# A change to a kernel

A Trainium2 kernel in raw Bass for eight cores. Each change is traced through the code before it is run; then its result is given, and at the end why.

## The inputs

From the reference program:

~~~python
kernel_name = 'mk_recurrent_d1_jaxref_2048_2eecd5'
~~~

The reference program's inputs, by name, type and shape, before any split over the cores:

~~~text
L0_attn_x: float32 [8, 2048, 2048]
L0_attn_cache_k: float32 [2, 4096, 4, 1, 128]
L0_attn_cache_v: float32 [2, 4096, 4, 1, 128]
L0_attn_wqkv: float32 [3072, 2048]
L0_attn_wo: float32 [2048, 2048]
L0_attn_norm_w: float32 [2048]
L0_ffn_w_gate: float32 [8192, 2048]
L0_ffn_w_up: float32 [8192, 2048]
L0_ffn_w_down: float32 [2048, 8192]
L0_ffn_ln_weight: float32 [8192]
~~~

## The kernel

This version passes the check below. Parts that the changes do not touch are left out, as marked.

~~~python
from contextlib import ExitStack
import numpy as np
import ml_dtypes
import concourse.bass as bass
import concourse.mybir as mybir
from concourse.bass_utils import run_bass_kernel_spmd
F32 = mybir.dt.float32
BF16 = mybir.dt.bfloat16
I16 = mybir.dt.int16
F16 = mybir.dt.float16
F8 = mybir.dt.float8e4
ALU = mybir.AluOpType
ACT = mybir.ActivationFunctionType
AX = mybir.AxisListType
NCORES = 8
S = 2048
D = 2048
DQK = 3072
DI = 8192
HD = 128
NH = 16
NKV = 4
NT = S // 128
NF = D // 128
NI = DI // 128
NB = DI // 512
NQD = NB * 8
INV127 = float(np.float32(1.0) / np.float32(127.0))
SCALE = float(np.float32(1.0) / np.sqrt(np.float64(HD)).astype(np.float32))
TPI = 2 * np.pi
# ... lines 31 to 35 left out
HPI2 = float(np.float32(np.pi / 2 - np.float64(np.float32(np.pi / 2))))
SINMAX = 3.141592502593994
NEL = float(D * DI)
UNITS = [(t, m) for m in (0, 1) for t in range(4)] + [(t, m) for t in (4, 5) for m in (0, 1)]
UNITS += [(t, m) for m in range(2, 6) for t in range(6)] + [(t, m) for t in range(6, 14) for m in range(6)]
UNITS += [(14, 0), (15, 0)] + [(t, m) for t in (14, 15) for m in range(1, 6)]
OORDER = ((0, 1, 2, 3), (2, 3, 0, 1), (0, 1, 2, 3), (2, 3, 0, 1))
OLOADS = [(qb, o) for qb in range(4) for o in OORDER[qb][0 if qb == 0 else 2:]]
OLOAD = {(qb, o): max(i for i, (z, n) in enumerate(OLOADS) if n == o and z <= qb) for qb in range(4) for o in range(4)}
def qkv_schedule():
    seq = [("A", 0), ("V", 0), ("B", 0), ("C", 0), ("X", 0), ("mm", 0), ("A", 1), ("V", 1), ("tab",),
           ("B", 1), ("C", 1), ("X", 1), ("mm", 1), ("A", 2), ("V", 2), ("B", 2), ("C", 2), ("X", 2), ("mm", 2),
           ("A", 3), ("V", 3), ("B", 3), ("C", 3), ("X", 3)]
    start = {3: 4, 5: 5} | {27 + 6 * k: 6 + k for k in range(8)} | {73: 14, 77: 15}
    k = 0
    for i in range(3, len(UNITS) + 3):
        if i < len(UNITS):
            seq.append(("mm", i))
        for back, what in ((7, "XS"), (3, "C"), (3, "X"), (2, "B"), (1, "V"), (0, "A")):
            if i - back in start:
                seq.append((what, start[i - back]))
        if i == 6:
            seq += [("XS", t) for t in range(4)]
        if i == 3:
            seq.append(("rope", 0))
        if i - 2 < len(UNITS):
            seq.append(("rope", i - 2))
        if i - 3 >= 0 and UNITS[i - 3][1] < 5:
            seq.append(("tp", i - 3))
        if i % 2 == 0 and 36 <= i < 96:
            seq.append(("piece", k))
            k += 1
    return seq, k
def att_schedule(k):
    seq = [("sc", 0)]
    slots = {0: [("onA", 0)], 1: [("onB", 0), ("onA", 1)], 2: [("ot", 0), ("onB", 1), ("onA", 2)],
             3: [("ot", 1), ("onB", 2), ("onA", 3)], 4: [("ot", 2), ("onB", 3)], 5: [("ot", 3)]}
# ... lines 73 to 94 left out
QKV, NPQ = qkv_schedule()
ATT = att_schedule(NPQ)
def summed(k):
    odd = sum(i % 2 for i in range(NPQ, k + 1))
    return ("pcv", odd) if k >= NPQ and k % 2 else ("pc", k + 1 - odd)
def fills_before(hh):
    qb, h = divmod(hh, NH)
    return sum(NH * (2 * b + 2) for b in range(qb)) + h * (2 * qb + 2)
def unit_evictions(i):
    return sum(UNITS[n][1] < 5 for n in range(i + 1)), sum(UNITS[n][1] == 5 for n in range(i + 1))
MADE = {}
# ... lines 106 to 111 left out
def quad_pieces(q):
    nb, p = divmod(q, 8)
    out = [("w", nb + 1, i // 4, i % 4) for i in (2 * p, 2 * p + 1)] if nb + 1 < NB else []
    if q < 55:
        out += [("s", i) for i in range(q * 128 // 55, (q + 1) * 128 // 55)]
    elif 56 <= q < 120:
        out += [("d", i) for i in (2 * q - 112, 2 * q - 111)]
    return out
def part(q, i):
    return [p for p in quad_pieces(q) if (p[0] == "w") == (i == 0)] if 0 <= q < NQD else []
FIRST = [("w", 0, i // 4, i % 4) for i in range(16)]
PIECES = FIRST + [p for q in range(NQD) for p in quad_pieces(q)]
PNO = {p: n for n, p in enumerate(PIECES)}
CNO = {p: n for n, p in enumerate(p for p in PIECES if p[0] != "s")}
def pieces_done(n):
    return sum(p[0] != "s" for p in PIECES[:n]), sum(p[0] == "s" for p in PIECES[:n])
def stored(last, i):
    return sum(n % 8 == i for n in range(1, unit_evictions(last)[0] + 1))
class Sem:
    def __init__(self, handle):
        self.h = handle
        self.n = 0
class Chain:
    def __init__(self, eng, own):
        self.eng, self.own, self.last = eng, own, None
    def wait(self):
        if self.last is not None:
            self.eng.wait_ge(self.last.h, self.last.n)
    def done(self, inst, sem=None):
        sem = sem or self.own
        inst.then_inc(sem.h, 1)
        sem.n += 1
        self.last = sem
SEMS = (
    "dve act c_ident c_neg c_norm c_freq c_tpos red sin tab vset "
    "x_in0 x_in1 xs var rr spb xi xb xT0 xT1 xf_st wq_in0 wq_in1 wq_in2 wq_in3 wq_in4 wq_in5 mm evq evv rot kT_in0 kT_in1 kT_in2 "
    "rq_st0 rq_st1 rq_st2 rq_st3 rq_st4 rq_st5 rq_st6 rq_st7 "
    "pc_in0 pc_in1 pc pcv qh_in0 qh_in1 qh_in2 scm ex pvm pve osq ovar orr oxi oq oT0 oT1 wo_in0 wo_in1 wom woe "
    "sa_st0 sa_st1 sa_st2 sa_st3 wsum wtm wsc "
    "xa_in0 xa_in1 xa_in2 xa_in3 xa_in4 xa_in5 xa_in6 xa_in7 asum fp_in0 fp_in1 fp_in2 fp_in3 ci tern t1 t2 t3 t4 "
    "prod cp1 cp2 cp3 si0 si1 g0 u1 u0 hprod hsq hln h_st0 h_st1 h_st2 lnw_in0 lnw_in1 "
    "dsum dtot dtm dwsc d8 d8_st0 d8_st1 "
    "hvar hrr hsp dw_in0 dw_in1 dw_in2 dw_in3 dw_in4 dw_in5 dw_in6 dw_in7 dw_in8 hr_in hb hT0 hT1 dm gsil "
    "xr_in0 xr_in1 sa_in0 sa_in1 osum out_st0 out_st1"
).split()
KT, VT, WP = 0, 16384, 32896
XT, XF, XI, RQ, RT, CT, ST, XD = 49280, 147584, 172160, 180352, 188544, 192640, 196736, 200832
WQ = [0] + [65664 + i * 16384 for i in range(5)]
TMP = 131200
QH, PR, OB, QOF, WO, OI, SQ, SAS, NRM = 49280, 61568, 94336, 127104, 143488, 176256, 184448, 188544, 200704
QO = [180352, 192640]
XA = [49280 + p * 14336 for p in range(3)] + [94336 + p * 14336 for p in range(5)]
WB = [0, 166016]
FP = [WP, WP + 4096, WP + 8192, WP + 12288]
HS, SG0, D8, CI, SB, LNW, SG1 = 28672, 31744, 92288, 194688, 198784, 204928, 206976
DWO = [49280 + f * 2048 for f in range(21)] + [94336 + f * 2048 for f in range(35)] + [
    166016 + f * 2048 for f in range(8)]
HF = [0, 182400]
HB, HI, HR, XR, SA, GO = 16384, 24576, WP, 198784, 202880, 204928
DBANKS = [(0, 2), (4, 6), (1, 3), (5, 7)]
ARENA = 208064
EARLY = 204928
def build_program():
    nc = bass.Bass("TRN2", target_bir_lowering=False)
    def dram(name, shape, dt, kind):
        return nc.dram_tensor(name, shape, dt, kind=kind).ap()
# ... lines 178 to 199 left out
    def small(name, cols, dt=F32):
        return nc.alloc_sbuf_tensor(name, [128, cols], dt).ap()
    ident = small("ident", 128, BF16)
# ... lines 203 to 211 left out
    def st(name, i):
        return stat[name][:, i:i + 1]
    arena = nc.alloc_sbuf_tensor("arena", [128, ARENA // 2], BF16)
    places = {}
    def at(name, off, cols, dt):
        key = (name, off, cols)
        if key not in places:
            a = arena.ap()[:, off // 2:off // 2 + cols * (4 if dt == F32 else 1 if dt == F8 else 2) // 2]
            places[key] = a if dt == BF16 else a.bitcast(dt)
        return places[key]
# ... lines 222 to 227 left out
    def kT(g, c):
        return at("kT", KT + (g * S + c * 128) * 2, 128, BF16)
    def vdst(t):
        return at("v", VT + t * 1032, 516, BF16).rearrange("p (g n) -> p g n", n=129)[:, :, 0:128]
    def v129(c, g):
        return at("v", VT + c * 1032 + g * 258, 129, BF16)
    def wp(k):
        return at("wp", WP + (k % 2) * 8192, 2048, F32)
    def fp(k):
        return at("fp", FP[k % 4], 1024, F32)
    def xt(t):
        return at("xt", XT + (t % 2) * 8192, 2048, F32)
    def xf(t, f):
        return at("xf", XF + (t % 6) * 4096 + f * 256, 128, BF16)
    def xb(t, dt=BF16):
        return at("xbt" if dt == BF16 else "xi", XI + (t % 2) * 4096, 2048, dt)
    def wq(m, f):
        return at("wq", WQ[m] + f * 1024, 512, BF16)
    def rq(i):
        return at("rq", RQ + (i % 8) * 1024, 512, BF16)
    def prob(hh, c, c0, n):
        return at("pr", PR + (hh % 2) * 16384 + c * 1024 + c0 * 2, n, BF16)
    def ob(qb, j, n=2048):
        return at("ob", OB + (qb % 2) * 16384 + j * 4096, n, BF16)
    def xa(p, i, f=0, n=128):
        return at("xa", XA[p] + i * 2048 + f * 256, n, BF16 if i < 3 else F16)
    def wb(nb, i, f=0, n=512):
        return at("wb", WB[nb % 2] + i * 4096 + f * 512, n, F8)
    def hs(k):
        return at("hs", HS + (k % 3) * 1024, 512, BF16)
    def ci(n):
        return at("ci", (HS if n < 16 else CI) + (n % 2) * 2048, 1024, I16)
    def sb(i):
        return at("sb", SB + i * 2048, 512, F32)
    def unit(k):
        q, i = divmod(k, 2)
        return q // 8, 2 * (q % 8) + 1 - i
    def dw(f, n):
        return at("dw", DWO[f] + n * 512, 512, F8)
    banks = [nc.alloc_psum_tensor(f"bank{i}", [128, 512], F32) if i >= 4 else None for i in range(8)]
    quad = nc.alloc_psum_tensor("quad", [128, 2048], F32)
    def bank(i, c0=0, n=512):
        return banks[i].ap()[:, c0:c0 + n] if i >= 4 else quad.ap()[:, i * 512 + c0:i * 512 + c0 + n]
    def wsrc(k):
        w, i = divmod(k, 64)
        return (wg_d, wu_d)[w][i // 4][:, (i % 4) * 2048:(i % 4 + 1) * 2048]
    def psrc(p):
        if p[0] == "w":
            _, nb, j, r = p
            return (wg_d, wu_d)[r % 2][nb][:, ((r // 2) * 4 + j) * 1024:((r // 2) * 4 + j + 1) * 1024]
        return wd_d[p[1] // 2][:, (p[1] % 2) * 1024:(p[1] % 2 + 1) * 1024]
    def sync_program(e, s):
        def load_x(t):
            e.dma_start(xt(t), x_d[t * 128:(t + 1) * 128, :]).then_inc(s[f"x_in{t % 2}"].h, 16)
        def load_piece(k):
            e.dma_start(wp(k), wsrc(k)).then_inc(s[f"pc_in{k % 2}"].h, 16)
        def load_q(k):
            qb, hg = divmod(k, 4)
            dst = at("qh", QH + (k % 3) * 4096, 2048, BF16).rearrange("p (h n) -> p h n", n=512)
            e.dma_start_transpose(dst, qk_d[qb * 512:(qb + 1) * 512, hg * 512:(hg + 1) * 512]).then_inc(
                s[f"qh_in{k % 3}"].h, 16)
        def load_k(i):
            last = max(n for n, (t, m) in enumerate(UNITS) if t < (4, 8, NT)[i])
            for j in range(8):
                e.wait_ge(s[f"rq_st{j}"].h, stored(last, j) * 16)
            t0, t1 = ((0, 4), (4, 8), (8, NT))[i]
            dst = at("kTall", KT, NKV * S, BF16).rearrange("p (h n) -> p h n", n=S)[:, :, t0 * 128:t1 * 128]
            e.dma_start_transpose(dst, qk_d[t0 * 128:t1 * 128, 2048:2560]).then_inc(s[f"kT_in{i}"].h, 16)
        def load_fp(n):
            if n >= 4:
                cis, sums = pieces_done(n - 3)
                e.wait_ge(s["ci"].h, cis)
                if sums:
                    e.wait_ge(s["dsum"].h, sums)
            e.dma_start(fp(n), psrc(PIECES[n])).then_inc(s[f"fp_in{n % 4}"].h, 16)
        def load_xa(p):
            for dst, src in ((xa(p, 0, 0, 2048), xf_d[2 * p]), (xa(p, 2, 0, 1024), xf_d[2 * p + 1][:, 1024:2048]),
                             (at("a21", XA[p] + 6 * 2048, 1024, BF16), xf_d[2 * p + 1][:, 0:1024])):
                e.dma_start(dst, src).then_inc(s[f"xa_in{p}"].h, 16)
        def load_dw(g):
            f0, f1 = 7 * g, 7 * g + (7 if g < 8 else 8)
            e.dma_start(at("dwg", DWO[f0], (f1 - f0) * D, F8).rearrange("p (f n) -> p f n", n=D),
                        dw_d[:, f0:f1, :]).then_inc(s[f"dw_in{g}"].h, 16)
        load_x(0)
        load_x(1)
        e.dma_start(ident, ident_d).then_inc(s["c_ident"].h, 16)
        e.dma_start(freq, bass.AP(freq_d.tensor, 0, [[0, 128], [1, 64]])).then_inc(s["c_freq"].h, 16)
        e.dma_start(tpos, tpos_d).then_inc(s["c_tpos"].h, 16)
        e.dma_start(neg, neg_d).then_inc(s["c_neg"].h, 16)
        load_piece(0)
        load_piece(1)
        for item in QKV:
            if item[0] == "B" and item[1] + 2 < NT:
                e.wait_ge(s["xi"].h, item[1] + 1)
                load_x(item[1] + 2)
            elif item[0] == "X":
                t = item[1]
                e.wait_ge(s["xb"].h, t + 1)
                if t >= 6:
                    e.wait_ge(s["mm"].h, max(i for i, u in enumerate(UNITS) if u[0] == t - 6) + 1)
                    e.wait_ge(s["xf_st"].h, (t - 5) * 16)
                e.dma_start_transpose(at("xft", XF + (t % 6) * 4096, 2048, BF16).rearrange("p (f n) -> p f n", n=128),
                                      xb(t)).then_inc(s[f"xT{t % 2}"].h, 16)
            elif item[0] == "XS":
                t = item[1]
                e.wait_ge(s[f"xT{t % 2}"].h, (t // 2 + 1) * 16)
                e.dma_start(xf_d[t], at("xft", XF + (t % 6) * 4096, 2048, BF16)).then_inc(s["xf_st"].h, 16)
            elif item[0] == "tp":
                i = item[1]
                t, m = UNITS[i]
                n = unit_evictions(i)[0]
                e.wait_ge(s["rot"].h, n)
                e.dma_start(qk_d[t * 128:(t + 1) * 128, m * 512:(m + 1) * 512], rq(n)).then_inc(
                    s[f"rq_st{n % 8}"].h, 16)
                if i == 87:
                    e.wait_ge(s["mm"].h, UNITS.index((15, 0)) + 1)
                    e.wait_ge(s["xi"].h, NT)
                    load_k(0)
                    for k in range(3):
                        load_q(k)
            elif item[0] == "piece":
                sem, count = summed(item[1])
                e.wait_ge(s[sem].h, count)
                load_piece(item[1] + 2)
        load_k(1)
        load_k(2)
        wo_n = 0
        for item in ATT:
            if item[0] == "pv" and item[1] % 4 == 3 and item[1] // 4 + 3 < 16:
                k = item[1] // 4
                e.wait_ge(s["scm"].h, fills_before(4 * k + 4))
                load_q(k + 3)
            elif item[0] == "piece":
                sem, count = summed(item[1])
                e.wait_ge(s[sem].h, count)
                if item[1] + 2 < 128:
                    load_piece(item[1] + 2)
                elif item[1] == 127:
                    for n in range(4):
                        load_fp(n)
            elif item[0] == "ot":
# ... lines 369 to 371 left out
                if j == 0:
                    e.wait_ge(s["mm"].h, len(UNITS))
                    if qb > 0:
                        e.wait_ge(s["wom"].h, 16 * qb)
                e.dma_start_transpose(at("qoft", QOF + j * 4096, 2048, BF16).rearrange("p (f n) -> p f n", n=128),
                                      at("qot", QO[n % 2], D, BF16)).then_inc(s[f"oT{n % 2}"].h, 16)
            elif item[0] == "wo":
# ... lines 379 to 384 left out
                if wo_n == 49:
                    e.wait_ge(s["xf_st"].h, NT * 16)
                    e.wait_ge(s["pvm"].h, 128)
                    e.wait_ge(s["pve"].h, 128)
# ... lines 389 to 398 left out
        for q in range(NQD + 2):
# ... lines 400 to 422 left out
            if q == 123:
                e.wait_ge(s["ci"].h, len(CNO))
                for i in range(3):
                    e.wait_ge(s[f"h_st{i}"].h, ((241 - i) // 3 + 1) * 16)
# ... lines 427 to 434 left out
        e.wait_ge(s["hsq"].h, NB * NT)
        e.wait_ge(s["prod"].h, len(MADE))
        load_h(e, s, 1)
        for t in range(NT):
# ... lines 439 to 447 left out
    def store_h(e, s, k):
        nb, t = unit(k)
        e.wait_ge(s["hln"].h, k + 1)
        e.dma_start(h_d[t][:, nb * 512:(nb + 1) * 512], hs(k)).then_inc(s[f"h_st{k % 3}"].h, 16)
    def load_h(e, s, t):
        if t > 0:
            e.wait_ge(s["hb"].h, 4 * t)
        e.dma_start(at("hr", HR, DI, BF16), h_d[t]).then_inc(s["hr_in"].h, 16)
    def transpose_h(e, s, n):
        t, q = divmod(n, 4)
        e.wait_ge(s["hb"].h, n + 1)
        if q == 0 and t >= 2:
            e.wait_ge(s["dm"].h, 2 * (t - 1))
        e.dma_start_transpose(at("hfq", HF[t % 2] + q * 4096, 2048, BF16).rearrange("p (f n) -> p f n", n=128),
                              at("hbq", HB + (n % 2) * 4096, 2048, BF16)).then_inc(s[f"hT{n % 2}"].h, 16)
# ... lines 463 to 479 left out
    def gpsimd_program(e, s):
        for m in range(6):
            if m == 5:
                e.wait_ge(s["tab"].h, 1)
            dst = at("wqb", WQ[m], NF * 512, BF16).rearrange("p (c n) -> p c n", n=512)
            for hf in range(2):
                e.dma_start(dst[:, hf * 8:hf * 8 + 8, :],
                            wqkvT_d[hf * 1024:(hf + 1) * 1024, m * 512:(m + 1) * 512].rearrange(
                                "(c p) n -> p c n", p=128)).then_inc(s[f"wq_in{m}"].h, 16)
        e.wait_ge(s["mm"].h, len(UNITS))
        e.wait_ge(s["evq"].h, unit_evictions(len(UNITS) - 1)[0])
        e.wait_ge(s["xf_st"].h, NT * 16)
        e.dma_start(at("nrm", NRM, D, BF16), bass.AP(normw_d.tensor, 0, [[0, 128], [1, D]])).then_inc(
            s["c_norm"].h, 16)
        for k, (qb, o) in enumerate(OLOADS):
            if k >= 2:
                e.wait_ge(s["wom"].h, max(16 * z + 4 * OORDER[z].index(n) for z, n in OLOAD if OLOAD[z, n] == k - 2) + 4)
            dst = at("wob", WO + (k % 2) * 16384, NF * 512, BF16).rearrange("p (c n) -> p c n", n=512)
            for hf in range(2):
# ... lines 499 to 503 left out
        def load_lnw(nb):
            if nb >= 2:
                e.wait_ge(s["hln"].h, (nb - 1) * NT)
            e.dma_start(at("lnw", LNW + (nb % 2) * 1024, 512, BF16),
                        bass.AP(lnw_d.tensor, nb * 512, [[0, 128], [1, 512]])).then_inc(s[f"lnw_in{nb % 2}"].h, 16)
        def differ(sem, nb, j, out, a, b):
            e.tensor_tensor(wb(nb, out, 2 * j, 1024), wb(nb, a, 2 * j, 1024), wb(nb, b, 2 * j, 1024),
                            ALU.subtract, saturate=False).then_inc(s[sem].h, 1)
        load_lnw(0)
        load_lnw(1)
        for q in range(1, NQD - 7):
# ... lines 515 to 526 left out
            else:
# ... lines 528 to 530 left out
                if j == 3:
                    e.wait_ge(s["t2"].h, 4 * nb + 4)
                    differ("t4", nb, 3, 6, 1, 4)
            if p == 4 and nb >= 2:
                load_lnw(nb)
    def tensor_program(e, s):
        def evicted(i):
            nq, nv = unit_evictions(i)
            if UNITS[i][1] < 5:
                e.wait_ge(s["evq"].h, nq)
            else:
                e.wait_ge(s["evv"].h, nv)
        for item in QKV:
            if item[0] == "mm":
                i = item[1]
                t, m = UNITS[i]
                e.wait_ge(s[f"wq_in{m}"].h, 32)
                e.wait_ge(s[f"xT{t % 2}"].h, (t // 2 + 1) * 16)
                if i >= 8:
                    evicted(i - 8)
                for f in range(NF):
                    mm = e.matmul(bank(i % 8), xf(t, f), wq(m, f), start=(f == 0), stop=(f == NF - 1))
                mm.then_inc(s["mm"].h, 1)
        e.wait_ge(s["c_neg"].h, 16)
        wo_n = 0
        for item in ATT:
            if item[0] == "sc":
                hh = item[1]
                qb, h = divmod(hh, NH)
                g, k = h // 4, hh // 4
                if h == 0:
# ... lines 562 to 565 left out
                for fill in range(2 * qb + 2):
# ... lines 567 to 569 left out
                    else:
                        evicted(88 + 2 * n)
                        evicted(89 + 2 * n)
                    for half in range(2):
                        c = fill * 2 + half
# ... lines 575 to 578 left out
                        else:
                            e.matmul(bank(dst, cc * 128, 512 - cc * 128), kT(g, c), qT[:, cc * 128:512],
                                     start=True, stop=True)
                            mm = e.matmul(bank(dst, cc * 128, 128), ident, neg, start=False, stop=True,
                                          skip_group_check=True)
                    mm.then_inc(s["scm"].h, 1)
            elif item[0] == "pv":
                hh = item[1]
# ... lines 587 to 589 left out
                for jp in range(2):
# ... lines 591 to 594 left out
                    for j in (2 * jp, 2 * jp + 1):
                        last = 4 * qb + j
                        for c in range(last + 1):
                            mm = e.matmul(bank(4 + jp, (j % 2) * 129, 129), prob(hh, c, j * 128, 128), v129(c, g),
                                          start=(c == 0), stop=(c == last))
                    mm.then_inc(s["pvm"].h, 1)
            elif item[0] == "wo":
                _, qb, o, j = item
# ... lines 603 to 610 left out
                else:
                    e.wait_ge(s["woe"].h, max(wo_n - 3, 48))
                    e.wait_ge(s["ex"].h, fills_before(64))
                    dst = wo_n % 4
                e.wait_ge(s[f"oT{j % 2}"].h, (2 * qb + j // 2 + 1) * 16)
                e.wait_ge(s[f"wo_in{k % 2}"].h, (k // 2 + 1) * 32)
                for f in range(NF):
                    mm = e.matmul(bank(dst), at("qof", QOF + j * 4096 + f * 256, 128, BF16),
                                  at("wo", WO + (k % 2) * 16384 + f * 1024, 512, BF16),
                                  start=(f == 0), stop=(f == NF - 1))
                mm.then_inc(s["wom"].h, 1)
                wo_n += 1
                if wo_n == 48:
                    e.wait_ge(s["wsum"].h, 1)
                    e.wait_ge(s["woe"].h, 48)
                    e.matmul(bank(6, 0, 2), onesq, wtot[:, 0:2], start=True, stop=True).then_inc(s["wtm"].h, 1)
        e.wait_ge(s["woe"].h, 64)
        def product(name, q, dst, a, b, start):
            nb, p = divmod(q, 8)
            for f in range(8):
                mm = e.matmul(bank(dst), xa(p, a, f), wb(nb, b, f), start=(start and f == 0), stop=(f == 7),
                              skip_group_check=not start)
            mm.then_inc(s["prod"].h, 1)
        for q in range(NQD + 1):
            nb, p = divmod(q, 8)
# ... lines 636 to 669 left out
            if q == 55:
                e.wait_ge(s["dtot"].h, 1)
                e.matmul(bank(6, 0, 1), onesq, wtot[:, 2:3], start=True, stop=True).then_inc(s["dtm"].h, 1)
        e.wait_ge(s["dwsc"].h, 1)
        for t in range(NT):
            for half in range(2):
# ... lines 676 to 689 left out
                for f in range(NI):
# ... lines 691 to 694 left out
                    for n in range(2):
                        mm = e.matmul(bank(DBANKS[hh % 4][n]), at("hf", HF[t % 2] + f * 256, 128, BF16),
                                      dw(f, half * 2 + n), start=(f == 0), stop=(f == NI - 1))
                mm.then_inc(s["dm"].h, 1)
    def vector_program(v, s):
        c = Chain(v, s["dve"])
        def small_rsqrt(r, x, tmp):
            c.wait()
            c.done(v.tensor_tensor(tmp, r, r, ALU.mult))
            c.wait()
            c.done(v.tensor_tensor(tmp, tmp, x, ALU.mult))
            c.wait()
            c.done(v.tensor_scalar(tmp, tmp, -0.5, 1.5, ALU.mult, ALU.add))
            c.wait()
            c.done(v.tensor_tensor(r, r, tmp, ALU.mult))
        def tables():
            v.wait_ge(s["c_freq"].h, 16)
            v.wait_ge(s["c_tpos"].h, 16)
            ang = at("ang", TMP, 1024, F32)
            ki = at("ki", TMP + 4096, 1024, I16)
            r = [at("ared", TMP + 6144 + i * 4096, 1024, F32) for i in range(2)]
            c.wait()
            c.done(v.tensor_tensor(ang.rearrange("p (t n) -> p t n", n=64),
                                   bass.AP(tpos.tensor, tpos.offset, [tpos.ap[0], [1, NT], [0, 64]]),
                                   bass.AP(freq.tensor, freq.offset, [freq.ap[0], [0, NT], [1, 64]]), ALU.mult))
            for half in range(2):
                if half == 1:
                    c.wait()
                    c.done(v.tensor_scalar(ang, ang, HPI1, HPI2, ALU.add, ALU.add))
                c.wait()
                c.done(v.tensor_single_scalar(ki, ang, INV2PI, ALU.mult))
                c.wait()
                c.done(v.scalar_tensor_tensor(r[half], ki, -PI1, ang, ALU.mult, ALU.add))
                c.wait()
                c.done(v.scalar_tensor_tensor(r[half], ki, -PI2, r[half], ALU.mult, ALU.add))
                c.wait()
                c.done(v.scalar_tensor_tensor(r[half], ki, -PI3, r[half], ALU.mult, ALU.add))
                c.wait()
                c.done(v.tensor_scalar(r[half], r[half], SINMAX, -SINMAX, ALU.min, ALU.max), s["red"])
        def scale_tables(t):
            ct, stb = at("ct", CT + t * 256, 64, F32), at("st", ST + t * 256, 64, F32)
            if t == 0:
                v.wait_ge(s["sin"].h, 2)
            c.wait()
            c.done(v.tensor_scalar_mul(ct, ct, st("c_ax", t)))
            c.done(v.tensor_scalar_mul(stb, stb, st("c_ax", t)), s["tab"] if t == 0 else None)
        c.done(v.memset(onesq, 1.0))
        c.done(v.memset(at("vall", VT, NT * 516, BF16), 1.0), s["vset"])
        for item in QKV:
            what = item[0]
            if what == "A":
                t = item[1]
                v.wait_ge(s[f"x_in{t % 2}"].h, (t // 2 + 1) * 16)
                c.done(v.reduce_max(st("c_max", t), xt(t), axis=AX.X))
                c.done(v.tensor_reduce(st("c_min", t), xt(t), axis=AX.X, op=ALU.min))
            elif what == "V":
                t = item[1]
                m, t1 = st("c_m", t), st("c_t1", t)
                v.wait_ge(s["xs"].h, t + 1)
                c.done(v.tensor_single_scalar(m, st("c_sum", t), 1.0 / D, ALU.mult))
                c.wait()
                c.done(v.tensor_scalar(t1, m, m, -1e-5, ALU.mult, ALU.add))
                c.wait()
                c.done(v.scalar_tensor_tensor(st("c_t2", t), st("c_ssq", t), 1.0 / D, t1, ALU.mult, ALU.subtract),
                       s["var"])
            elif what == "tab":
                tables()
                scale_tables(0)
            elif what == "B":
                t = item[1]
                m, r, t1, t2 = st("c_m", t), st("c_r", t), st("c_t1", t), st("c_t2", t)
                v.wait_ge(s["rr"].h, t + 1)
                small_rsqrt(r, t2, t1)
                c.wait()
                c.done(v.scalar_tensor_tensor(t1, st("c_min", t), -1.0, m, ALU.mult, ALU.add))
                c.wait()
                c.done(v.scalar_tensor_tensor(t2, st("c_max", t), m, t1, ALU.subtract, ALU.max))
                c.wait()
                c.done(v.tensor_scalar(t1, t2, r, 1e-5, ALU.mult, ALU.max))
                c.wait()
                c.done(v.reciprocal(t2, t1))
                c.wait()
                c.done(v.tensor_scalar(st("c_sp", t), t2, 127.0, r, ALU.mult, ALU.mult))
                c.wait()
                c.done(v.tensor_scalar(st("c_bp", t), m, st("c_sp", t), -1.0, ALU.mult, ALU.mult), s["spb"])
                ax = st("c_ax", t)
                c.done(v.tensor_single_scalar(ax, t1, INV127, ALU.mult))
                if t > 0:
                    scale_tables(t)
            elif what == "C":
                t = item[1]
                v.wait_ge(s["xi"].h, t + 1)
                c.done(v.tensor_copy(xb(t), xb(t, I16)), s["xb"])
            elif what == "rope":
                i = item[1]
                t, m = UNITS[i]
                if m == 5:
                    continue
                n = unit_evictions(i)[0]
                t2 = at("rt2", RT, 512, F32)
                t1 = at("rt1", RT + 2048, 512, F32).rearrange("p (h k n) -> p h k n", k=2, n=64)
                ct, stb = at("ct", CT + t * 256, 64, F32), at("st", ST + t * 256, 64, F32)
                v.wait_ge(s["mm"].h, i + 1)
                c.wait()
                c.done(v.tensor_tensor(t1, bank(i % 8).rearrange("p (h k n) -> p h k n", k=2, n=64),
                                       bass.AP(ct.tensor, ct.offset, [ct.ap[0], [0, 4], [0, 2], [1, 64]]), ALU.mult))
                c.done(v.tensor_tensor(t2.rearrange("p (h k n) -> p h k n", k=2, n=64),
                                       bank(i % 8).rearrange("p (h k n) -> p h k n", k=2, n=64),
                                       bass.AP(stb.tensor, stb.offset, [stb.ap[0], [0, 4], [0, 2], [1, 64]]),
                                       ALU.mult), s["evq"])
                if n > 8:
                    v.wait_ge(s[f"rq_st{n % 8}"].h, ((n - 1) // 8) * 16)
                c.wait()
                out = rq(n).rearrange("p (h k n) -> p h k n", k=2, n=64)
                t2 = t2.rearrange("p (h k n) -> p h k n", k=2, n=64)
                c.done(v.tensor_tensor(out[:, :, 0, :], t1[:, :, 0, :], t2[:, :, 1, :], ALU.subtract))
                c.done(v.tensor_tensor(out[:, :, 1, :], t1[:, :, 1, :], t2[:, :, 0, :], ALU.add), s["rot"])
        def clip(p):
            n = CNO[p]
            v.wait_ge(s["ci"].h, n + 1)
            src = ci(n)
            if p[0] == "w":
                _, nb, j, r = p
                if nb >= 2 and j + r == 0:
                    v.wait_ge(s["prod"].h, MADE[("P3", 8 * nb - 9)])
                dst, sem = wb(nb, (0, 5, 1, 2)[r], 2 * j, 1024), s["tern"]
# ... lines 821 to 825 left out
            c.wait()
            c.done(v.tensor_scalar(dst, src, 1.0, -1.0, ALU.min, ALU.max, saturate=False), sem)
        def differ(sem, nb, j, out, a, b):
            c.wait()
            c.done(v.tensor_tensor(wb(nb, out, 2 * j, 1024), wb(nb, a, 2 * j, 1024), wb(nb, b, 2 * j, 1024),
                                   ALU.subtract, saturate=False), s[sem])
        def sums(p):
            a11, a12, a22 = (xa(p, i, 0, 1024) for i in range(3))
            s1, s2, s3, s4 = (xa(p, i, 0, 1024) for i in range(3, 7))
            a21 = at("a21", XA[p] + 6 * 2048, 1024, BF16)
            v.wait_ge(s[f"xa_in{p}"].h, 48)
            c.done(v.tensor_tensor(s1, a21, a22, ALU.add), s["asum"])
            c.done(v.tensor_tensor(s3, a11, a21, ALU.subtract), s["asum"])
            c.wait()
            c.done(v.tensor_tensor(s2, s1, a11, ALU.subtract), s["asum"])
            c.wait()
            c.done(v.tensor_tensor(s4, a12, s2, ALU.subtract), s["asum"])
        v.wait_ge(s["mm"].h, len(UNITS))
        for i in range(8):
            v.wait_ge(s[f"rq_st{i}"].h, 160)
        wo_n = 0
        for item in ATT:
# ... lines 848 to 928 left out
        def weigh(k):
            nb, t = unit(k)
            if k % 16 == 0:
                v.wait_ge(s[f"lnw_in{nb % 2}"].h, (nb // 2 + 1) * 16)
            v.wait_ge(s["hsq"].h, k + 1)
            c.wait()
            c.done(v.tensor_tensor(hs(k), hs(k), at("lnw", LNW + (nb % 2) * 1024, 512, BF16), ALU.mult), s["hln"])
        def largest(k):
            nb, t = unit(k)
            c.wait()
            c.done(v.reduce_max(hmx[:, t * NB + nb:t * NB + nb + 1], hs(k), axis=AX.X, apply_absolute_value=True))
        def times(k, up, sg):
            if k >= 3:
                v.wait_ge(s[f"h_st{k % 3}"].h, (k // 3) * 16)
            c.wait()
            c.done(v.scalar_tensor_tensor(hs(k), up, st("c_au", unit(k)[1]), sg, ALU.mult, ALU.mult), s["hprod"])
        def scales(t0, t1):
            def part(name):
                return stat[name][:, t0:t1]
# ... lines 948 to 965 left out
        def quantize(t, q):
            n = t * 4 + q
            if t <= 1 and q == 0:
                v.wait_ge(s["prod"].h, MADE[("P3", 119)] if t == 0 else len(MADE))
            if q == 0:
                v.wait_ge(s["hr_in"].h, (t + 1) * 16)
            c.wait()
            c.done(v.tensor_scalar_mul(at("hi", HI, 2048, I16), at("hrq", HR + q * 4096, 2048, BF16), st("h_sp", t)))
            if n >= 2:
                v.wait_ge(s[f"hT{n % 2}"].h, (n // 2) * 16)
            c.wait()
            c.done(v.tensor_copy(at("hbq", HB + (n % 2) * 4096, 2048, BF16), at("hi", HI, 2048, I16)), s["hb"])
# ... lines 978 to 1030 left out
        def combine(t, n):
            k = t * 4 + n
            i = k % 2
            xr, sa, go = at("xr", XR + i * 2048, 512, F32), at("sa", SA + i * 1024, 512, BF16), at("go", GO + i * 1024, 512, BF16)
            v.wait_ge(s["gsil"].h, k + 1)
            v.wait_ge(s[f"sa_in{i}"].h, (k // 2 + 1) * 16)
            c.done(v.tensor_tensor(go, go, sa, ALU.mult))
            v.wait_ge(s[f"xr_in{i}"].h, (k // 2 + 1) * 16)
            c.wait()
            c.done(v.tensor_tensor(xr, xr, go, ALU.add), s["osum"])
# ... lines 1041 to 1046 left out
    def scalar_program(a, s):
        c = Chain(a, s["act"])
        def sum_piece(k):
            a.wait_ge(s[f"pc_in{k % 2}"].h, (k // 2 + 1) * 16)
            c.done(a.activation(wp(k), wp(k), ACT.Abs, accum_out=wacc[:, k:k + 1]), s["pc"])
        def round_piece(p):
            n, k = PNO[p], CNO[p]
            a.wait_ge(s[f"fp_in{n % 4}"].h, (n // 4 + 1) * 16)
            if k >= 2:
                prior = [x for x, z in CNO.items() if z < k - 1]
                nw = sum(x[0] == "w" for x in prior)
                a.wait_ge(s["tern"].h, nw)
                if k - 1 - nw:
                    a.wait_ge(s["d8"].h, k - 1 - nw)
            sc = wsc[:, 5:6] if p[0] == "d" else wsc[:, 2 + p[3] % 2:3 + p[3] % 2]
            c.done(a.activation(ci(k), fp(n), ACT.Copy, scale=sc), s["ci"])
        def sum_down(p):
            n = PNO[p]
            a.wait_ge(s[f"fp_in{n % 4}"].h, (n // 4 + 1) * 16)
            c.done(a.activation(fp(n), fp(n), ACT.Abs, accum_out=dacc[:, p[1]:p[1] + 1]), s["dsum"])
        for item in QKV:
            what = item[0]
            if what == "A":
                t = item[1]
                a.wait_ge(s[f"x_in{t % 2}"].h, (t // 2 + 1) * 16)
                c.wait()
                c.done(a.activation(at("xid", XD, 2048, BF16), xt(t), ACT.Copy, accum_out=st("c_sum", t)))
                c.wait()
                c.done(a.activation(at("xid", XD, 2048, BF16), xt(t), ACT.Square, accum_out=st("c_ssq", t)), s["xs"])
            elif what == "V":
                t = item[1]
                a.wait_ge(s["var"].h, t + 1)
                c.done(a.activation(st("c_r", t), st("c_t2", t), ACT.Ln))
                c.wait()
                c.done(a.activation(st("c_r", t), st("c_r", t), ACT.Exp, scale=-0.5), s["rr"])
            elif what == "tab":
                for half in range(2):
                    a.wait_ge(s["red"].h, half + 1)
                    src = at("ared", TMP + 6144 + half * 4096, 1024, F32)
                    c.done(a.activation(at("sincos", (ST, CT)[half], 1024, F32), src, ACT.Sin), s["sin"])
            elif what == "B":
                t = item[1]
                a.wait_ge(s["spb"].h, t + 1)
                if t >= 2:
                    a.wait_ge(s[f"xT{t % 2}"].h, (t // 2) * 16)
                c.wait()
                c.done(a.activation(xb(t, I16), xt(t), ACT.Identity, bias=st("c_bp", t),
                                    scale=st("c_sp", t)), s["xi"])
            elif what == "rope":
                i = item[1]
                t, m = UNITS[i]
                if m == 5:
                    a.wait_ge(s["mm"].h, i + 1)
                    a.wait_ge(s["vset"].h, 1)
                    c.done(a.activation(vdst(t), bank(i % 8).rearrange("p (g n) -> p g n", n=128), ACT.Copy,
                                        scale=st("c_ax", t)), s["evv"])
            elif what == "piece":
                sum_piece(item[1])
        a.wait_ge(s["mm"].h, len(UNITS))
        for item in ATT:
            what = item[0]
            if what == "sc":
                hh = item[1]
                qb, h = divmod(hh, NH)
                if hh >= 2:
                    a.wait_ge(s["pvm"].h, 2 * (hh - 1))
                for fill in range(2 * qb + 2):
                    n = fills_before(hh) + fill
                    a.wait_ge(s["scm"].h, n + 1)
                    if fill < 2 * qb:
                        c.done(a.activation(prob(hh, fill * 2, 0, 1024), quad.ap()[:, (n % 2) * 1024:(n % 2 + 1) * 1024],
                                            ACT.Exp, scale=SCALE), s["ex"])
                    else:
                        for half in range(2):
                            cc = (fill - 2 * qb) * 2 + half
                            w = 512 - cc * 128
                            c.done(a.activation(prob(hh, 4 * qb + cc, cc * 128, w),
                                                bank((n % 2) * 2 + half, cc * 128, w), ACT.Exp, scale=SCALE),
                                   s["ex"] if half else None)
            elif what == "piece" and item[1] % 2 == 0:
                sum_piece(item[1])
# ... lines 1128 to 1141 left out
        def square(k):
            nb, t = unit(k)
            a.wait_ge(s["hprod"].h, k + 1)
            c.wait()
            c.done(a.activation(bank(7), hs(k), ACT.Square, accum_out=hss[:, t * NB + nb:t * NB + nb + 1]), s["hsq"])
        def copy(i, q, name, free, n):
            a.wait_ge(s["prod"].h, MADE[(name, q)])
            if n > 0:
                a.wait_ge(s[free].h, n)
            c.done(a.activation(sb(i), bank(q % 2), ACT.Copy), s[f"cp{i + 1}"])
        def silu(i, q, src):
            c.done(a.activation(at("sg", (SG0, SG1)[i], 512, BF16), src, ACT.Silu,
                                scale=st("c_ag", 2 * (q % 8) + i)), s[f"si{i}"])
        def roots(t0, t1):
            a.wait_ge(s["hvar"].h, 1 if t0 == 0 else 2)
            r = stat["h_r"][:, t0:t1]
            c.done(a.activation(r, stat["h_t2"][:, t0:t1], ACT.Ln))
            c.wait()
            c.done(a.activation(r, r, ACT.Exp, scale=-0.5), s["hrr"])
        def pieces(q, i):
            for p in part(q, i):
                if p[0] == "s":
                    sum_down(p)
                else:
                    if p == ("d", 0):
                        a.wait_ge(s["dwsc"].h, 1)
                    round_piece(p)
# ... lines 1169 to 1204 left out
    with ExitStack() as stack:
        s = {n: Sem(stack.enter_context(nc.semaphore(n))) for n in SEMS}
# ... lines 1207 to 1213 left out
def _blocks(w):
    return np.ascontiguousarray(w.T.reshape(NF, 128, NB, 512).transpose(2, 1, 0, 3).reshape(NB, 128, NF * 512))
# ... lines 1216 to 1231 left out
def kernel(**inputs):
    x = np.asarray(inputs["L0_attn_x"], dtype=np.float32)
    shared = _prep_shared({k: np.asarray(v, dtype=np.float32)
                           for k, v in inputs.items() if "cache" not in k and k != "L0_attn_x"})
    nc = build_program()
    in_maps = []
    for c in range(NCORES):
        m = {"x": np.ascontiguousarray(x[c])}
        m.update(shared)
        in_maps.append(m)
    res = run_bass_kernel_spmd(nc, in_maps, core_ids=list(range(NCORES)))
    return np.stack([np.asarray(r["out"], dtype=np.float32) for r in res.results])
~~~

## The check

Each version is built for the chip and then run in the instruction-level simulator with its race detector on. The run must end, and the outputs must be finite and agree with the reference within bounds. A version can fail by a data race, a semaphore race, a deadlock, NaN or inf, wrong values, a read of memory that it has not written, or a refusal by the build. The simulator fills memory that was never written with NaN and refuses most reads of bytes that still belong to an earlier tile.

## Change 1, to the kernel above

~~~diff
--- before.py
+++ after.py
@@ -42,11 +42,14 @@
 OORDER = ((0, 1, 2, 3), (2, 3, 0, 1), (0, 1, 2, 3), (2, 3, 0, 1))
 OLOADS = [(qb, o) for qb in range(4) for o in OORDER[qb][0 if qb == 0 else 2:]]
 OLOAD = {(qb, o): max(i for i, (z, n) in enumerate(OLOADS) if n == o and z <= qb) for qb in range(4) for o in range(4)}
+def unit_bank(i):
+    return i % 6 if i < 36 else i % 8
+PRIOR = {i: max([j for j in range(i) if unit_bank(j) == unit_bank(i)], default=None) for i in range(len(UNITS))}
 def qkv_schedule():
-    seq = [("A", 0), ("V", 0), ("B", 0), ("C", 0), ("X", 0), ("mm", 0), ("A", 1), ("V", 1), ("tab",),
+    seq = [("A", 0), ("V", 0), ("B", 0), ("C", 0), ("X", 0), ("mm", 0), ("A", 1), ("V", 1),
            ("B", 1), ("C", 1), ("X", 1), ("mm", 1), ("A", 2), ("V", 2), ("B", 2), ("C", 2), ("X", 2), ("mm", 2),
-           ("A", 3), ("V", 3), ("B", 3), ("C", 3), ("X", 3)]
-    start = {3: 4, 5: 5} | {27 + 6 * k: 6 + k for k in range(8)} | {73: 14, 77: 15}
+           ("tab",), ("A", 3), ("V", 3), ("B", 3), ("C", 3), ("X", 3)]
+    start = {4: 4, 6: 5} | {27 + 6 * k: 6 + k for k in range(8)} | {73: 14, 77: 15}
     k = 0
     for i in range(3, len(UNITS) + 3):
         if i < len(UNITS):
@@ -144,7 +147,7 @@
         self.last = sem
 SEMS = (
     "dve act c_ident c_neg c_norm c_freq c_tpos red sin tab vset "
-    "x_in0 x_in1 xs var rr spb xi xb xT0 xT1 xf_st wq_in0 wq_in1 wq_in2 wq_in3 wq_in4 wq_in5 mm evq evv rot kT_in0 kT_in1 kT_in2 "
+    "x_in0 x_in1 xs var rr spb xi xb xtm xev xT0 xT1 xf_st wq_in0 wq_in1 wq_in2 wq_in3 wq_in4 wq_in5 mm evq evv rot kT_in0 kT_in1 kT_in2 "
     "rq_st0 rq_st1 rq_st2 rq_st3 rq_st4 rq_st5 rq_st6 rq_st7 "
     "pc_in0 pc_in1 pc pcv qh_in0 qh_in1 qh_in2 scm ex pvm pve osq ovar orr oxi oq oT0 oT1 wo_in0 wo_in1 wom woe "
     "sa_st0 sa_st1 sa_st2 sa_st3 wsum wtm wsc "
@@ -276,6 +279,11 @@
             _, nb, j, r = p
             return (wg_d, wu_d)[r % 2][nb][:, ((r // 2) * 4 + j) * 1024:((r // 2) * 4 + j + 1) * 1024]
         return wd_d[p[1] // 2][:, (p[1] % 2) * 1024:(p[1] % 2 + 1) * 1024]
+    def transposed(e, s, t):
+        if t < 6:
+            e.wait_ge(s["xev"].h, 2 * t + 2)
+        else:
+            e.wait_ge(s[f"xT{t % 2}"].h, (t // 2 - 2) * 16)
     def sync_program(e, s):
         def load_x(t):
             e.dma_start(xt(t), x_d[t * 128:(t + 1) * 128, :]).then_inc(s[f"x_in{t % 2}"].h, 16)
@@ -314,23 +322,20 @@
         e.dma_start(freq, bass.AP(freq_d.tensor, 0, [[0, 128], [1, 64]])).then_inc(s["c_freq"].h, 16)
         e.dma_start(tpos, tpos_d).then_inc(s["c_tpos"].h, 16)
         e.dma_start(neg, neg_d).then_inc(s["c_neg"].h, 16)
-        load_piece(0)
-        load_piece(1)
         for item in QKV:
             if item[0] == "B" and item[1] + 2 < NT:
                 e.wait_ge(s["xi"].h, item[1] + 1)
                 load_x(item[1] + 2)
-            elif item[0] == "X":
+            elif item[0] == "X" and item[1] >= 6:
                 t = item[1]
                 e.wait_ge(s["xb"].h, t + 1)
-                if t >= 6:
-                    e.wait_ge(s["mm"].h, max(i for i, u in enumerate(UNITS) if u[0] == t - 6) + 1)
-                    e.wait_ge(s["xf_st"].h, (t - 5) * 16)
+                e.wait_ge(s["mm"].h, max(i for i, u in enumerate(UNITS) if u[0] == t - 6) + 1)
+                e.wait_ge(s["xf_st"].h, (t - 5) * 16)
                 e.dma_start_transpose(at("xft", XF + (t % 6) * 4096, 2048, BF16).rearrange("p (f n) -> p f n", n=128),
                                       xb(t)).then_inc(s[f"xT{t % 2}"].h, 16)
             elif item[0] == "XS":
                 t = item[1]
-                e.wait_ge(s[f"xT{t % 2}"].h, (t // 2 + 1) * 16)
+                transposed(e, s, t)
                 e.dma_start(xf_d[t], at("xft", XF + (t % 6) * 4096, 2048, BF16)).then_inc(s["xf_st"].h, 16)
             elif item[0] == "tp":
                 i = item[1]
@@ -339,6 +344,9 @@
                 e.wait_ge(s["rot"].h, n)
                 e.dma_start(qk_d[t * 128:(t + 1) * 128, m * 512:(m + 1) * 512], rq(n)).then_inc(
                     s[f"rq_st{n % 8}"].h, 16)
+                if i == 30:
+                    load_piece(0)
+                    load_piece(1)
                 if i == 87:
                     e.wait_ge(s["mm"].h, UNITS.index((15, 0)) + 1)
                     e.wait_ge(s["xi"].h, NT)
@@ -541,15 +549,29 @@
             else:
                 e.wait_ge(s["evv"].h, nv)
         for item in QKV:
-            if item[0] == "mm":
+            if item[0] == "X" and item[1] < 6:
+                t = item[1]
+                if t == 0:
+                    e.wait_ge(s["c_ident"].h, 16)
+                e.wait_ge(s["xb"].h, t + 1)
+                for hf in range(2):
+                    if t > 0:
+                        e.wait_ge(s["xev"].h, 2 * t - 1 + hf)
+                    for f in range(8):
+                        mm = e.transpose(banks[6 + hf].ap().bitcast(BF16)[:, f * 128:(f + 1) * 128],
+                                         xb(t)[:, (hf * 8 + f) * 128:(hf * 8 + f + 1) * 128], ident)
+                    mm.then_inc(s["xtm"].h, 1)
+            elif item[0] == "mm":
                 i = item[1]
                 t, m = UNITS[i]
                 e.wait_ge(s[f"wq_in{m}"].h, 32)
-                e.wait_ge(s[f"xT{t % 2}"].h, (t // 2 + 1) * 16)
-                if i >= 8:
-                    evicted(i - 8)
+                transposed(e, s, t)
+                if PRIOR[i] is not None:
+                    evicted(PRIOR[i])
+                elif i >= 36:
+                    e.wait_ge(s["xev"].h, 12)
                 for f in range(NF):
-                    mm = e.matmul(bank(i % 8), xf(t, f), wq(m, f), start=(f == 0), stop=(f == NF - 1))
+                    mm = e.matmul(bank(unit_bank(i)), xf(t, f), wq(m, f), start=(f == 0), stop=(f == NF - 1))
                 mm.then_inc(s["mm"].h, 1)
         e.wait_ge(s["c_neg"].h, 16)
         wo_n = 0
@@ -759,7 +781,8 @@
                        s["var"])
             elif what == "tab":
                 tables()
-                scale_tables(0)
+                for t in range(3):
+                    scale_tables(t)
             elif what == "B":
                 t = item[1]
                 m, r, t1, t2 = st("c_m", t), st("c_r", t), st("c_t1", t), st("c_t2", t)
@@ -779,7 +802,7 @@
                 c.done(v.tensor_scalar(st("c_bp", t), m, st("c_sp", t), -1.0, ALU.mult, ALU.mult), s["spb"])
                 ax = st("c_ax", t)
                 c.done(v.tensor_single_scalar(ax, t1, INV127, ALU.mult))
-                if t > 0:
+                if t > 2:
                     scale_tables(t)
             elif what == "C":
                 t = item[1]
@@ -796,10 +819,10 @@
                 ct, stb = at("ct", CT + t * 256, 64, F32), at("st", ST + t * 256, 64, F32)
                 v.wait_ge(s["mm"].h, i + 1)
                 c.wait()
-                c.done(v.tensor_tensor(t1, bank(i % 8).rearrange("p (h k n) -> p h k n", k=2, n=64),
+                c.done(v.tensor_tensor(t1, bank(unit_bank(i)).rearrange("p (h k n) -> p h k n", k=2, n=64),
                                        bass.AP(ct.tensor, ct.offset, [ct.ap[0], [0, 4], [0, 2], [1, 64]]), ALU.mult))
                 c.done(v.tensor_tensor(t2.rearrange("p (h k n) -> p h k n", k=2, n=64),
-                                       bank(i % 8).rearrange("p (h k n) -> p h k n", k=2, n=64),
+                                       bank(unit_bank(i)).rearrange("p (h k n) -> p h k n", k=2, n=64),
                                        bass.AP(stb.tensor, stb.offset, [stb.ap[0], [0, 4], [0, 2], [1, 64]]),
                                        ALU.mult), s["evq"])
                 if n > 8:
@@ -1087,18 +1110,26 @@
             elif what == "B":
                 t = item[1]
                 a.wait_ge(s["spb"].h, t + 1)
-                if t >= 2:
-                    a.wait_ge(s[f"xT{t % 2}"].h, (t // 2) * 16)
+                if 2 <= t < 8:
+                    a.wait_ge(s["xtm"].h, 2 * t - 2)
+                elif t >= 8:
+                    transposed(a, s, t - 2)
                 c.wait()
                 c.done(a.activation(xb(t, I16), xt(t), ACT.Identity, bias=st("c_bp", t),
                                     scale=st("c_sp", t)), s["xi"])
+            elif what == "X" and item[1] < 6:
+                t = item[1]
+                for hf in range(2):
+                    a.wait_ge(s["xtm"].h, 2 * t + hf + 1)
+                    c.done(a.activation(at("xfh", XF + t * 4096 + hf * 2048, 1024, BF16),
+                                        banks[6 + hf].ap().bitcast(BF16), ACT.Copy), s["xev"])
             elif what == "rope":
                 i = item[1]
                 t, m = UNITS[i]
                 if m == 5:
                     a.wait_ge(s["mm"].h, i + 1)
                     a.wait_ge(s["vset"].h, 1)
-                    c.done(a.activation(vdst(t), bank(i % 8).rearrange("p (g n) -> p g n", n=128), ACT.Copy,
+                    c.done(a.activation(vdst(t), bank(unit_bank(i)).rearrange("p (g n) -> p g n", n=128), ACT.Copy,
                                         scale=st("c_ax", t)), s["evv"])
             elif what == "piece":
                 sum_piece(item[1])
~~~

### Trace

1. The hunks, in order.
 - `unit_bank`, `PRIOR`: units 0–35 use PSUM banks 0–5, later units use `i % 8`; a map gives the previous user of a bank.
 - `qkv_schedule`: `("tab",)` moves behind `("mm", 2)`; starts of tiles 4 and 5 move from 3 and 5 to 4 and 6.
 - `SEMS`: adds `xtm` and `xev`.
 - `transposed(e, s, t)`: waits `xev` for t < 6, otherwise `xT{t%2}` at `(t//2-2)*16`.
 - `sync_program`: the two head calls `load_piece(0)`, `load_piece(1)` go; the DMA transpose stays for t >= 6 only; XS uses `transposed`; the two calls reappear in the "tp" branch under `if i == 30:`.
 - `tensor_program`: PE transposes of `xb(t)` into banks 6 and 7 for t < 6; `mm` waits through `transposed` and `PRIOR`.
 - `vector_program`: `scale_tables` for t = 0, 1, 2 at "tab"; rope reads `unit_bank(i)`.
 - `scalar_program`: B waits on `xtm` or `transposed`; X copies banks 6/7 into XF; the V eviction uses `unit_bank(i)`.

2. PE transposes and their evictions. For t = 0, PE waits `c_ident >= 16` and `xb >= 1`, then eight 128-column bf16 transposes fill 2048 bytes of bank 6 and eight fill bank 7. `xtm` becomes 1, then 2. ACT waits `2*t+hf+1`, which is 1 then 2, and copies 1024 columns to `XF + t*4096 + hf*2048`. For t = 1, PE waits `xev >= 1` before bank 6 and 2 before bank 7. For t = 5 it waits 9 and 10, which are tile 4's two evictions. The reuse is ordered. The transpose output has the input dtype, which is what the Trainium skill's PSUM page allows for transposes; all pairs are aligned words.

3. Does `xb` get overwritten while PE reads it? ACT's B for t = 2 waits `xtm >= 2`, both halves of tile 0; for t = 7 it waits 12, through tile 5. For t = 8 `transposed(a, s, 6)` waits `xT0 >= 16`, the first DMA transpose on that semaphore, that of tile 6. Tile 7 gives `xT1 >= 16`, and tile 15 gives (7-2)*16 = 80, the fifth of 7, 9, 11, 13, 15. The counts agree with the reduced number of DMA transposes.

4. XF readers. For t < 6, `mm` and XS wait `xev >= 2t+2`, which covers both halves. Tile 6 reuses slot 0: the sync queue waits `mm` through the last unit of tile 0, plus `xf_st >= 16`. Unit 30, the last of tile 0, is appended at i = 30 ahead of `("X", 6)`, since `start[27] = 6` places X at i = 30. No circular wait arises there.

5. PSUM banks of the units. Unit 6 goes to bank 0, with prior 0; unit 35 to bank 5, with prior 29. Unit 36 goes to bank 4 with prior 34, and unit 40 to bank 0 with prior 30. Units 38 and 39 are the first in banks 6 and 7, so `PRIOR` is None and they wait `xev >= 12`, all evictions. Unit 46 has prior 38. The last unit, 95, uses bank 7 with prior 87. `evicted` picks `evq` or `evv` by the prior's m, so the order holds; rope and the V copy read the same `unit_bank(i)`.

6. Schedule of early tiles. With start 4, tile 4 has X at i = 7, ahead of unit 8, which is (4, 0). With start 6, tile 5 has X at i = 9, ahead of unit 10, which is (5, 0). "tab" follows B 0, 1, 2, so `c_ax` exists for those three tiles; tile 3 scales itself in its B, after "tab". Rope 0 comes later. TMP ends at 131200+6144+8192 = 145536, below XF at 147584, so the table scratch and the transposed tiles are disjoint; WQ[5] overlays TMP, and GpSimd waits `tab >= 1`, raised after `sin >= 2`.

7. The moved piece loads. The calls now sit in `elif item[0] == "tp":` under `if i == 30:`, where `i = item[1]`. Is there a `("tp", 30)` item? The append is `if i - 3 >= 0 and UNITS[i - 3][1] < 5: seq.append(("tp", i - 3))`. UNITS by index:
 - 0–7: m 0, 1 with t 0–3.
 - 8–11: t 4, 5 with m 0, 1.
 - 12–17: m = 2; 18–23: m = 3; 24–29: m = 4; 30–35: m = 5, t 0–5.
 Unit 30 is therefore (0, 5), and the test `UNITS[30][1] < 5` is false. At loop i = 33 nothing is appended. The "tp" items go from 29 straight to 36, so the body under `if i == 30:` never executes. For comparison, `i == 87` is (14, 2): 84 = (14, 0), 85 = (15, 0), 86 = (14, 1), 87 = (14, 2), so that branch does run.

8. Can another place issue pieces 0 and 1? The other printed calls are `load_piece(item[1] + 2)` in the QKV and ATT loops, starting from piece 2. The head calls were removed. In QKV the first `("piece", 0)` is appended at i = 36. The sync queue then computes `summed(0)`: NPQ is 30 (even i from 36 to 94), so k = 0 gives `odd = 0` and `("pc", 1)`. Sync waits `pc >= 1` before `load_piece(2)`.

9. Who raises `pc`? In the QKV loop, ACT's `sum_piece(0)`: `a.wait_ge(s["pc_in0"].h, 16)`, then the Abs activation with `s["pc"]`. `pc_in0` is raised only by `load_piece` of an even k: piece 0 is never issued, and piece 2 stands behind sync's wait for `pc >= 1`. Sync waits for ACT, and ACT waits for sync. Both stop in order: ACT never reaches the rest of its QKV items, sync never issues later transposes or loads, and PE and DVE then run out of inputs. The cycle does not depend on timing.

10. Remaining places. Left-out lines (parts of `att_schedule`, `clip`, `finish`, `gpsimd_program`, `scales`) do not bear on this: the attention phase is behind the stop on both queues, and the QKV loops of sync and ACT are printed whole.

11. Weighing. The transposes, bank rotation and counts in steps 2 to 6 hold together under printed waits. The fault in steps 7 to 9 is certain on every schedule: unit 30 is a V unit and has no "tp" item, so the first two weight pieces are never loaded, and sync and ACT wait on `pc` and `pc_in0` for ever. The forecast is a deadlock around unit 36 of the QKV phase.

Verdict before the run: it deadlocks (chance of passing: 3 in 100).

### Result

The version deadlocked.

~~~text
DeadlockException: Deadlock detected!
simulate(): machine quiescent with 5 timeline(s) still parked — deadlock:
  Core 0: SP waits for ACT, ACT waits for SP.
  Core 0: SP is stuck at I-150 (EventSemaphore, just before kernel.py:291): pc (Sem147) is 0 and must be >= 1. ACT I-32326 (Activation, kernel.py:1074) would add 1, but comes 1 instruction after I-32325, where ACT is stuck; 78 more instructions would add to it.
  Core 0: ACT is stuck at I-32325 (EventSemaphore, just before kernel.py:1074): pc_in0 (Sem145) is 0 and must be >= 16. SP I-151 (DMACopy, kernel.py:291) would add 16, but comes 1 instruction after I-150, where SP is stuck; 62 more instructions would add to it.
  Core 0: PE is stuck at I-5180 (EventSemaphore, just before kernel.py:574): evv (Sem132) is 5 and must be >= 6. ACT I-32329 (Activation, kernel.py:1132) would add 1, but comes 4 instructions after I-32325, where ACT is stuck; 10 more instructions would add to it.
  Core 0: PL is stuck at I-3637 (EventSemaphore, just before kernel.py:500): mm (Sem130) is 37 and must be >= 96. PE I-5196 (Matmult, kernel.py:574) would add 1, but comes 16 instructions after I-5180, where PE is stuck; 58 more instructions would add to it.
  Core 0: DVE is stuck at I-24112 (EventSemaphore, just before kernel.py:822): mm (Sem130) is 37 and must be >= 38. PE I-5196 (Matmult, kernel.py:574) would add 1, but comes 16 instructions after I-5180, where PE is stuck; 58 more instructions would add to it.
~~~

## Trying a fix

Steps 7 to 9 found it: SP holds at `pc` 0 of 1 before line 291, ACT at `pc_in0` 0 of 16 before line 1074. The repair can issue pieces 0 and 1 from an existing "tp" item before `("piece", 0)`; unit 29, the nearest earlier one, keeps the delay.

~~~diff
--- before.py
+++ after.py
@@ -345,5 +345,5 @@
                 e.dma_start(qk_d[t * 128:(t + 1) * 128, m * 512:(m + 1) * 512], rq(n)).then_inc(
                     s[f"rq_st{n % 8}"].h, 16)
-                if i == 30:
+                if i == 29:
                     load_piece(0)
                     load_piece(1)
~~~

Unit 29 is (5, 4), so `("tp", 29)` exists and is appended at loop index 32, before `("piece", 0)` at 36. Its `rot` wait needs nothing from the pieces. The destinations at 32896 to 49280 meet no QKV buffer, and the `pc_in` counts return to their old values. The remaining risk is a fault in the later phases, which the deadlock hid and of which some lines are left out; the printed counts for transposes and banks agree. Chance of passing: 93 in 100.

The patched version passed the check.

The patched version passed, which confirms that the `"tp"` item of unit 29 exists and issues both loads in time; it was not run on a chip. The patch cures the fault and gives up nothing the change set out to do, since the loads stay out of the start-up. Calls put back ahead of the QKV loop would serve too, but would undo that delay. No run tested the bank rotation or the PE transposes alone.

## Why change 1 failed

The deciding rule, from the code and the message, is that a wait needs an increment that is not queued behind it. Before the change both loads stood ahead of the QKV loop, tied to no schedule item, so the first sums could always run. A chip would hang too: the Trainium skill's page on debugging hangs lists unsatisfiable semaphore waits as a cause (not run).

The trace in hindsight. Steps 7 to 9 decided it: the missing `("tp", 30)` item, the wait `pc >= 1`, and the `pc_in0` cycle. Recounted, unit 30 is (0, 5), NPQ is 30 and `summed(0)` is `("pc", 1)`.

Step 9 is false in one phrase, "PE and DVE then run out of inputs". DVE does wait for a matmul, but PE waits for `evv >= 6` at 5: unit 37 reuses bank 5 after unit 35, a V unit that ACT would evict after the stuck piece. The value `mm` 37 fits the forecast "around unit 36".

The patched version changes only the guard, and its pass supports steps 2 to 6 in the simulator. The cause did not rest on left-out lines.

To carry over. When a start-up load is moved under an equality test on a loop item, check from the schedule's own filter that the item exists and comes before the first wait that needs the load.
